# A change to a kernel

A Trainium2 kernel in raw Bass. Each change is traced through the code before it is run; then its result is given, and at the end why.

## The inputs

From the reference program:

~~~python
kernel_name = 'mk_adj_resnorm_d1_adj_512_bc9177'
_drawn_inputs = setup_inputs
def setup_inputs(seed: int = 0):
    np.random.seed(seed)
    _w = jnp.asarray
    def _rec_inputs():
        import jax
        import jax.numpy as jnp
        _gk = jax.random.key(seed)
        x = 7.22e-05 + 1 * jax.random.normal(jax.random.fold_in(_gk, 1), (16, 1024, 512), jnp.float32)
        _w = (1.0 + jnp.arange(1024, dtype=jnp.float32)) ** -0.5
        _w = _w / _w.mean()
        _pij = jnp.clip(0.00390625 * _w[:, None] * _w[None, :], 0.0, 1.0)
        _a = jax.random.uniform(jax.random.fold_in(_gk, 2), (16, 1024, 1024)) < _pij
        adj = _a.astype(jnp.int32)
        return x, adj
    x, adj = _rec_inputs()
    def _L0_gnn_setup():
        import jax, jax.numpy as jnp
        import numpy as np
        EMBED_DIM = 512
        N_HEADS = 8
        HEAD_DIM = EMBED_DIM // N_HEADS
        NEG_INF = -1000000000.0
        key = jax.random.key(seed)
        ks = jax.random.split(key, 10)
        bs, n_agents = (64, 256)
        inputs = jax.random.normal(ks[0], (bs, n_agents, EMBED_DIM), dtype=jnp.float32)
        adj = jax.random.randint(ks[1], (bs, n_agents, n_agents), 0, 2, dtype=jnp.int32)
        s = 1.0 / np.sqrt(EMBED_DIM)
        Wq = jax.random.normal(ks[2], (EMBED_DIM, EMBED_DIM), dtype=jnp.float32) * s
        Wk = jax.random.normal(ks[3], (EMBED_DIM, EMBED_DIM), dtype=jnp.float32) * s
        Wv = jax.random.normal(ks[4], (EMBED_DIM, EMBED_DIM), dtype=jnp.float32) * s
        Wo = jax.random.normal(ks[5], (EMBED_DIM, EMBED_DIM), dtype=jnp.float32) * s
        bq = jnp.zeros((EMBED_DIM,), jnp.float32)
        bk = jnp.zeros((EMBED_DIM,), jnp.float32)
        bv = jnp.zeros((EMBED_DIM,), jnp.float32)
        bo = jnp.zeros((EMBED_DIM,), jnp.float32)
        return {'inputs': inputs, 'adj': adj, 'Wq': Wq, 'bq': bq, 'Wk': Wk, 'bk': bk, 'Wv': Wv, 'bv': bv, 'Wo': Wo, 'bo': bo}
    _L0_gnn_all = _L0_gnn_setup()
    _L0_gnn_in = {k: v for k, v in _L0_gnn_all.items() if k in ('Wq', 'bq', 'Wk', 'bk', 'Wv', 'bv', 'Wo', 'bo', )}
    del _L0_gnn_all
    return {
        "x": x,
        "adj": adj,
        "L0_gnn_Wq": _L0_gnn_in["Wq"],
        "L0_gnn_bq": _L0_gnn_in["bq"],
        "L0_gnn_Wk": _L0_gnn_in["Wk"],
        "L0_gnn_bk": _L0_gnn_in["bk"],
        "L0_gnn_Wv": _L0_gnn_in["Wv"],
        "L0_gnn_bv": _L0_gnn_in["bv"],
        "L0_gnn_Wo": _L0_gnn_in["Wo"],
        "L0_gnn_bo": _L0_gnn_in["bo"],
    }
def setup_inputs(seed=0):
    import zlib
    import numpy as np
    out = dict(_drawn_inputs(seed))
    spreads = {'L0_gnn_bq': (0.0, 0.348),
     'L0_gnn_bk': (0.0, 0.8),
     'L0_gnn_bv': (0.0, 0.1),
     'L0_gnn_bo': (0.0, 0.1)}
    factors = {}
    for name, (base, spread) in spreads.items():
        noise = np.random.default_rng([zlib.crc32(name.encode()), seed]).standard_normal(out[name].shape)
        drawn = base * np.exp(spread * noise) if base else spread * noise
        out[name] = jnp.asarray(drawn.astype(out[name].dtype))
    for name, factor in factors.items():
        out[name] = (out[name] * factor).astype(out[name].dtype)
    return out
~~~

## The kernel

This version passes the check below. Parts that the changes do not touch are left out, as marked.

~~~python
import concourse.bass as bass
from concourse import mybir
from contextlib import ExitStack
F32 = mybir.dt.float32
F32R = mybir.dt.float32r
BF16 = mybir.dt.bfloat16
I32 = mybir.dt.int32
ALU = mybir.AluOpType
ACT = mybir.ActivationFunctionType
P = 128
BATCH, N, D = 16, 1024, 512
HEADS = 8
HD = D // HEADS
PAIRS = HEADS // 2
# ... lines 15 to 20 stand in the diff
TERMS = ((0, 0), (0, 1), (1, 0))
QH, QL, KH, KL = 0, 1, 2, 3
def until(engine, sem, r, per, count):
    if not isinstance(r, int):
        engine.wait_ge(sem, r * per + count)
    elif r * per + count > 0:
        engine.wait_ge(sem, r * per + count)
def one(b):
    return slice(b, b + 1) if isinstance(b, int) else bass.ds(b, 1)
def project(nc, xt, wq, bq, wk, bk, wv, bv, qk_all, v_all):
    ROUND = 2
    ROUNDS = BATCH // ROUND
    QK_ITEMS, V_ITEMS = 2 * PAIRS, QT // 2
    PER_HALF = QK_ITEMS + V_ITEMS
    ITEMS = 2 * PER_HALF
    BANKS = 8
    QK_RING, V_RING = 4, 2
    with ExitStack() as ctx:
        def sb(name, shape, dt):
            return ctx.enter_context(nc.sbuf_tensor(name, shape, dt))
        def sem(name):
            return ctx.enter_context(nc.semaphore(name))
        w_raw = sb("w_raw", [P, KD, D], F32)
        w_hi = sb("w_hi", [P, 3, KD, D], F32R)
        w_lo = sb("w_lo", [P, 3, KD, D], F32R)
        bias_qk = sb("bias_qk", [P, 2, PAIRS], F32)
        bias_v = sb("bias_v", [P, D], F32)
        x_raw = sb("x_raw", [P, KD, N], F32)
        xt_hi = sb("xt_hi", [P, 2, KD, N], F32R)
        xt_lo = sb("xt_lo", [P, 2, KD, N], F32R)
        out_qk = sb("out_qk", [P, QK_RING, 2, HALF], F32R)
        out_v = sb("out_v", [P, V_RING, D], F32)
        bank = [ctx.enter_context(nc.psum_tensor(f"bank{n}", [P, HALF], F32)) for n in range(BANKS)]
        w_in = sem("w_in")
        bias_in = sem("bias_in")
        w_hi_done = sem("w_hi_done")
        w_lo_done = sem("w_lo_done")
        x_in = [sem(f"x_raw_in{n}") for n in range(2)]
# ... lines 59 to 64 left out
        v_out = [sem(f"v_out{n}") for n in range(V_RING)]
        block = ctx.enter_context(nc.Block())
        def kind(n):
            half, m = n // PER_HALF, n % PER_HALF
            if m < QK_ITEMS:
                return half, (m // PAIRS, m % PAIRS), None
            return half, None, half * V_ITEMS + m - QK_ITEMS
# ... lines 72 to 75 left out
        def all_batches(engine, batch):
            for par in range(ROUND):
                batch(0, par)
            with engine.Fori(1, ROUNDS) as r:
                for par in range(ROUND):
                    batch(r, par)
        @block.sync
        def _(sp):
            def load_x(r, par):
                b = r * ROUND + par
                for half in range(2):
                    cols = slice(half * HALF, (half + 1) * HALF)
                    until(sp, x_split, r, 2 * ROUND, 2 * par + half - 1)
                    sp.nop(nofuse=True)
                    sp.dma_start(x_raw[:, :, cols],
                                 xt[one(b), :, cols].rearrange("o (k p) n -> p (o k) n", p=P)
                                 ).then_inc(x_in[half], 16)
            def load_w(n, w):
                if n:
                    sp.wait_ge(w_lo_done, n)
                sp.dma_start(w_raw[:, :, :], w.rearrange("(k p) n -> p k n", p=P)).then_inc(w_in, 16)
            def store(r, par, n):
                b = r * ROUND + par
                half, qk, tile = kind(n)
                until(sp, emptied, r, ROUND * ITEMS, par * ITEMS + n + 1)
                sp.nop(nofuse=True)
                if qk:
                    which, pair = qk
                    ring = qk_count(n) % QK_RING
                    sp.dma_start(qk_all[one(b), pair, :, 2 * which:2 * which + 2, half * HALF:(half + 1) * HALF]
# ... lines 106 to 113 stand in the diff
                    with nc.allow_non_contiguous_dma(reason="512 bias values, once"):
                        for n, v in enumerate((bq, bk)):
                            sp.dma_start(bias_qk[:, n, :], v.rearrange("(g p) -> p g", p=P)).then_inc(bias_in, 16)
                    sp.dma_start(bias_v[:, :], bv.rearrange("(a n) -> a n", a=1).to_broadcast([P, D])
                                 ).then_inc(bias_in, 16)
                    for n, w in enumerate((wq, wk, wv)):
                        load_w(n, w)
                for n in range(ITEMS):
                    if n == 1 and par == 0:
                        load_x(r, 1)
                    if n == 1 and par == 1:
                        load_x(r + 1, 0)
                    store(r, par, n)
            for par in range(ROUND):
                batch(0, par)
            with sp.Fori(1, ROUNDS - 1) as r:
                for par in range(ROUND):
                    batch(r, par)
            r = ROUNDS - 1
            for n in range(ITEMS):
                if n == 1:
                    load_x(r, 1)
                store(r, 0, n)
            for n in range(ITEMS):
                store(r, 1, n)
# ... lines 139 to 145 stand in the diff
                terms = [(a, b, k) for a, b in TERMS for k in range(KD)]
                for n, (a, b, k) in enumerate(terms):
                    lhs, rhs = parts(a, b, k)
                    last = nc.tensor.matmul(out, lhs, rhs, start=n == 0, stop=n == len(terms) - 1)
                last.then_inc(filled, 1)
            x, w = (xt_hi, xt_lo), (w_hi, w_lo)
            def batch(r, par):
                for n in range(ITEMS):
                    half, qk, tile = kind(n)
                    if n % PER_HALF == 0:
                        until(pe, x_split, r, 2 * ROUND, 2 * par + half + 1)
                    if r is 0 and par == 0 and half == 0 and n in (0, PAIRS, QK_ITEMS):
                        pe.wait_ge(w_lo_done, 1 + n // PAIRS)
                    until(pe, emptied, r, ROUND * ITEMS, par * ITEMS + n - BANKS + 1)
                    out = bank[n % BANKS][:, :]
                    if qk:
                        which, pair = qk
                        product(out, lambda i, j, k: (w[i][:, which, k, pair * P:(pair + 1) * P],
                                                      x[j][:, par, k, half * HALF:(half + 1) * HALF]))
# ... lines 165 to 168 left out
        def _(act):
            def split_x(r, par, half):
                until(act, x_in[half], r, 16 * ROUND, 16 * (par + 1))
                until(act, filled, r, ROUND * ITEMS, (par - 2) * ITEMS + (half + 1) * PER_HALF)
                cols = slice(half * HALF, (half + 1) * HALF)
                nc.scalar.activation(xt_hi[:, par, :, cols], x_raw[:, :, cols], ACT.Copy).then_inc(x_hi_done, 1)
            def high(r, par, n):
                half, qk, tile = kind(n)
                if not qk:
                    return
                which, pair = qk
                m = qk_count(n)
                until(act, qk_out[m % QK_RING], r, 16 * ROUND * 2 * QK_ITEMS // QK_RING,
                      16 + 16 * ((par * 2 * QK_ITEMS + m) // QK_RING))
                until(act, filled, r, ROUND * ITEMS, par * ITEMS + n + 1)
                nc.scalar.activation(out_qk[:, m % QK_RING, 0, :], bank[n % BANKS][:, :], ACT.Identity,
                                     bias=bias_qk[:, which, pair:pair + 1]).then_inc(high_done, 1)
            def batch(r, par, last=False):
                if r is 0 and par == 0:
                    split_x(0, 0, 0)
                    for n in range(3):
                        act.wait_ge(w_in, 16 * (n + 1))
                        nc.scalar.activation(w_hi[:, n, :, :], w_raw[:, :, :], ACT.Copy).then_inc(w_hi_done, 1)
                        if n == 0:
                            split_x(0, 0, 1)
                    act.wait_ge(bias_in, 48)
                for n in range(ITEMS):
                    high(r, par, n)
                    if n % PER_HALF == 3 and not last:
                        split_x(r if par == 0 else r + 1, 1 - par, n // PER_HALF)
            for par in range(ROUND):
                batch(0, par)
            with act.Fori(1, ROUNDS - 1) as r:
                for par in range(ROUND):
                    batch(r, par)
            batch(ROUNDS - 1, 0)
            batch(ROUNDS - 1, 1, last=True)
        @block.vector
        def _(dve):
# ... lines 208 to 214 stand in the diff
                nc.vector.tensor_tensor(xt_lo[:, par, :, cols], x_raw[:, :, cols],
                                        xt_hi[:, par, :, cols].bitcast(F32), ALU.subtract).then_inc(x_split, 1)
            def empty(r, par, n):
                half, qk, tile = kind(n)
                if qk:
                    which, pair = qk
                    m = qk_count(n)
                    until(dve, high_done, r, ROUND * 2 * QK_ITEMS, par * 2 * QK_ITEMS + m + 1)
                    nc.vector.scalar_tensor_tensor(out=out_qk[:, m % QK_RING, 1, :], in0=bank[n % BANKS][:, :],
                                                   scalar=bias_qk[:, which, pair:pair + 1],
# ... lines 225 to 232 stand in the diff
            def batch(r, par, last=False):
                if r is 0 and par == 0:
                    split_x(0, 0, 0)
                    for n in range(3):
                        dve.wait_ge(w_hi_done, n + 1)
                        nc.vector.tensor_tensor(w_lo[:, n, :, :], w_raw[:, :, :], w_hi[:, n, :, :].bitcast(F32),
                                                ALU.subtract).then_inc(w_lo_done, 1)
                        if n == 0:
                            split_x(0, 0, 1)
                    dve.wait_ge(bias_in, 48)
                for n in range(ITEMS):
                    empty(r, par, n)
                    if n % PER_HALF == 3 and not last:
                        split_x(r if par == 0 else r + 1, 1 - par, n // PER_HALF)
            for par in range(ROUND):
                batch(0, par)
            with dve.Fori(1, ROUNDS - 1) as r:
                for par in range(ROUND):
                    batch(r, par)
            batch(ROUNDS - 1, 0)
# ... lines 253 to 278 stand in the diff
        with engine.Fori(1, LAST) as r:
            for t in range(STEPS):
                slot(r, t)
        for t in range(STEPS + TAIL):
# ... lines 283 to 331 stand in the diff
        masks_made = sem("masks_made")
        scored = sem("scored")
        masked = sem("masked")
# ... lines 335 to 347 stand in the diff
        var_done = sem("var_done")
        std_done = sem("std_done")
        finished = sem("finished")
        z_free = [sem(f"z_free{n}") for n in range(Z_RING)]
        block = ctx.enter_context(nc.Block())
        def rows_of(t, b, q):
# ... lines 354 to 372 stand in the diff
                sp.dma_start(adj_in[:, n % 2, :], rows_of(adj, r + n // QT, n % QT)).then_inc(adj_in_done[n % 2], 16)
            def load_x(r, o):
                until(sp, summed, r, QT, o - 1)
                sp.nop(nofuse=True)
                sp.dma_start(x_res[:, o % 2, :], rows_of(x, r + o // QT, o % QT)).then_inc(x_in[o % 2], 16)
            def store(r, o):
                until(sp, finished, r, QT, o + 1)
# ... lines 380 to 433 stand in the diff
                until(pool, finished, r, QT, o)
                pool.nop(nofuse=True)
                nc.gpsimd.tensor_scalar(var_eps[:, :], mean_var[:, o % Z_RING, 1:2], LN_EPS, None,
                                        ALU.add).then_inc(var_done, 1)
                nc.gpsimd.tensor_scalar(neg_mean[:, :], mean_var[:, o % Z_RING, 0:1], -1.0, None,
                                        ALU.mult).then_inc(var_done, 1)
                until(pool, var_done, r, 2 * QT, 2 * (o + 1))
                nc.gpsimd.tensor_tensor(inv_std[:, :], var_eps[:, :], half_power[:, :], ALU.pow).then_inc(std_done, 1)
                until(pool, std_done, r, QT, o + 1)
# ... lines 443 to 465 stand in the diff
                    for n, (a, b) in enumerate(TERMS):
# ... lines 467 to 529 stand in the diff
                until(act, masked, r, TILES, 2 * t + head + 1)
# ... lines 531 to 632 stand in the diff
        'L0_gnn_Wo', 'L0_gnn_bo']
def kernel(**inputs):
    import numpy as _np
    import concourse.bacc as _bacc
    from concourse import mybir as _mybir
    from concourse.bass_utils import run_bass_kernel_spmd as _run
    inputs = dict(inputs)
    inputs['x_t'] = _np.swapaxes(_np.asarray(inputs['x']), 1, 2)
    nc = _bacc.Bacc("TRN2", target_bir_lowering=False, num_devices=1)
    arrays, args = {}, []
    for name in _INS:
        a = _np.ascontiguousarray(inputs[name])
        arrays[f"in_{name}_dram"] = a
        args.append(nc.dram_tensor(f"in_{name}_dram", a.shape, _mybir.dt.from_np(a.dtype), kind="ExternalInput").ap())
    out = nc.dram_tensor("out_0_dram", (BATCH, N, D), _mybir.dt.float32, kind="ExternalOutput").ap()
# ... lines 648 to 650 left out
~~~

## The check

Each version is built for the chip and then run in the instruction-level simulator with its race detector on. The run must end, and the outputs must be finite and agree with the reference within bounds. A version can fail by a data race, a semaphore race, a deadlock, NaN or inf, wrong values, a read of memory that it has not written, or a refusal by the build. The simulator fills memory that was never written with NaN and refuses most reads of bytes that still belong to an earlier tile.

## Change 1, to the kernel above

~~~diff
--- before.py
+++ after.py
@@ -15,6 +15,9 @@
 KD = D // P
 QT = N // P
 HALF = 512
+BLK = 32
+KB = P // BLK
+FJ = N // BLK
 SCALE = HD ** -0.5
 MASKED = -1e30
 LN_EPS = 1e-5
@@ -106,8 +109,10 @@
                                  .rearrange("o p w n -> p (o w) n"),
                                  out_qk[:, ring, :, :].bitcast(F32)).then_inc(qk_out[ring], 16)
                 else:
-                    sp.dma_start(v_all[one(b), tile * P:(tile + 1) * P, :].rearrange("o p n -> p (o n)"),
-                                 out_v[:, tile % V_RING, :]).then_inc(v_out[tile % V_RING], 16)
+                    for a in range(KB):
+                        sp.dma_start(v_all[one(b), :, :, KB * tile + a, :].rearrange("o g c d -> c (o g) d"),
+                                     out_v[a * BLK:(a + 1) * BLK, tile % V_RING, :].rearrange("c (g d) -> c g d", g=PAIRS)
+                                     ).then_inc(v_out[tile % V_RING], 16)
             def batch(r, par):
                 if isinstance(r, int) and par == 0:
                     load_x(r, 0)
@@ -139,7 +144,7 @@
             for n in range(QK_RING):
                 sp.wait_ge(qk_out[n], 16 + BATCH * 2 * QK_ITEMS // QK_RING * 16)
             for n in range(V_RING):
-                sp.wait_ge(v_out[n], 16 + BATCH * QT // V_RING * 16)
+                sp.wait_ge(v_out[n], KB * 16 + BATCH * QT // V_RING * KB * 16)
         @block.tensor
         def _(pe):
             def product(out, parts):
@@ -208,7 +213,7 @@
             for n in range(QK_RING):
                 dve.nop().then_inc(qk_out[n], 16)
             for n in range(V_RING):
-                dve.nop().then_inc(v_out[n], 16)
+                dve.nop().then_inc(v_out[n], KB * 16)
             def split_x(r, par, half):
                 until(dve, x_hi_done, r, 2 * ROUND, 2 * par + half + 1)
                 cols = slice(half * HALF, (half + 1) * HALF)
@@ -225,8 +230,8 @@
                                                    in1=out_qk[:, m % QK_RING, 0, :].bitcast(F32),
                                                    op0=ALU.add, op1=ALU.subtract).then_inc(emptied, 1)
                 else:
-                    until(dve, v_out[tile % V_RING], r, 16 * ROUND * QT // V_RING,
-                          16 + 16 * ((par * QT + tile) // V_RING))
+                    until(dve, v_out[tile % V_RING], r, KB * 16 * ROUND * QT // V_RING,
+                          KB * 16 + KB * 16 * ((par * QT + tile) // V_RING))
                     until(dve, filled, r, ROUND * ITEMS, par * ITEMS + n + 1)
                     nc.vector.tensor_tensor(out_v[:, tile % V_RING, :], bank[n % BANKS][:, :], bias_v[:, :],
                                             ALU.add).then_inc(emptied, 1)
@@ -253,26 +258,23 @@
             batch(ROUNDS - 1, 1, last=True)
 def attend(nc, x, adj, wo, bo, qk_all, v_all, out):
     FIRST, LAST = 0, BATCH - 1
-    STEPS = PAIRS * QT
+    HALVES = 2
+    T = 4
+    UNITS = HALVES * PAIRS
+    STEPS = UNITS * T
     TILES = 2 * STEPS
-    UNIT = 2
-    PARTS = 4
-    UNITS = STEPS // UNIT
-    PU = QT // UNIT
-    CH = UNIT * P
-    AHEAD = 3
-    TAIL = 16
-    RING = 4
-    Z_RING = 4
-    WO_SLOT = 8
+    CHUNKS = ((0, 11), (11, 22), (22, FJ))
+    NC = len(CHUNKS)
+    AHEAD = 2
+    RING = 2
+    Z_RING = 2
+    TAIL = 26
     def out_slot(o):
-        return o // QT * STEPS + 30 + 11 * (o % QT) // 7
-    def mask_slot(n):
-        return 3 * QT - 1 + n
+        return o // T * (STEPS // HALVES) + 23 + T * (o % T)
     def outs_of(r, t, shift=0):
         return [o for o in range(-QT if r is not FIRST else 0, QT) if out_slot(o) + shift == t]
     def masks_of(r, t, shift=0):
-        return [n for n in range(QT) if mask_slot(n) + shift == t] if r is not LAST else []
+        return [n for n in range(QT if r is not LAST else QT // HALVES) if T * n + 1 + shift == t]
     def rounds(engine, slot):
         for t in range(-AHEAD, STEPS):
             slot(FIRST, t)
@@ -283,49 +285,52 @@
             slot(LAST, t)
     def there(r, n, per):
         return not (r is FIRST and n < 0) and not (r is LAST and n >= per)
+    def q_tile(t):
+        t %= STEPS
+        return t // (T * PAIRS) * T + t % T
     with ExitStack() as ctx:
         def sb(name, shape, dt):
             return ctx.enter_context(nc.sbuf_tensor(name, shape, dt))
-        def pb(name, shape, dt):
-            return ctx.enter_context(nc.psum_tensor(name, shape, dt))
         def sem(name):
             return ctx.enter_context(nc.semaphore(name))
         wo_hi = sb("wo_hi", [P, PAIRS, D], F32R)
         wo_lo = sb("wo_lo", [P, PAIRS, D], F32R)
-        bias_o = sb("bias_o", [P, D], F32)
-        ident = sb("ident", [P, P], F32)
-        qk = sb("qk", [P, 2, 4, N], F32R)
-        v_pair = sb("v_pair", [P, 2, QT, P], F32)
+        bias_pad = sb("bias_pad", [P, D], F32R)
+        ones = sb("ones", [P, P], F32R)
+        q_part = sb("q_part", [P, 2, 2, T * P], F32R)
+        k_part = sb("k_part", [P, 2, 2, N], F32R)
+        v_block = sb("v_block", [P, FJ, P], F32)
         adj_in = sb("adj_in", [P, 2, N], I32)
         mask = sb("mask", [P, QT, N], BF16)
         prob = sb("prob", [P, RING, 2, N], F32)
         neg_max = sb("neg_max", [P, RING, 2], F32)
         row_sum = sb("row_sum", [P, RING, 2], F32)
         row_inv = sb("row_inv", [P, RING, 2], F32)
-        prob_t = sb("prob_t", [P, 2, QT, 2, CH], F32)
-        att_hi = sb("att_hi", [P, PAIRS, N], F32R)
-        att_lo = sb("att_lo", [P, PAIRS, N], F32R)
+        neg_one = sb("neg_one", [P, 2], F32)
+        prob_t = sb("prob_t", [P, 2, 2, FJ, T, BLK], F32)
+        att = sb("att", [P, HALVES, PAIRS, T * P], F32)
+        att_hi = sb("att_hi", [P, 2, PAIRS, P], F32R)
+        att_lo = sb("att_lo", [P, 2, PAIRS, P], F32R)
         x_res = sb("x_res", [P, 2, D], F32)
         z = sb("z", [P, Z_RING, D], F32)
-        wo_raw = z
         stats = sb("stats", [P, 6], F32)
         mean_var = sb("mean_var", [P, Z_RING, 2], F32)
         half_power = sb("half_power", [P, 1], F32)
         var_eps = sb("var_eps", [P, 1], F32)
         neg_mean = sb("neg_mean", [P, 1], F32)
         inv_std = sb("inv_std", [P, 1], F32)
-        score = [pb(f"score{n}", [P, N], F32) for n in range(2)]
-        turned = [pb(f"turned{n}", [P, HALF], F32) for n in range(2)]
-        mixed = pb("mixed", [P, HALF], F32)
-        outp = pb("outp", [P, HALF], F32)
+        wo_raw = att[:, 0, :, :]
+        bias_raw = att[:, 1, 0, :]
+        score = [ctx.enter_context(nc.psum_tensor(f"score{n}", [P, N], F32)) for n in range(2)]
+        mixed = ctx.enter_context(nc.psum_tensor("mixed", [P, KB, HALF], F32))
+        outp = mixed[:, 0, :]
         wo_in = sem("wo_in")
         bias_in = sem("bias_o_in")
+        consts = sem("consts")
         wo_hi_done = sem("wo_hi_done")
         wo_lo_done = sem("wo_lo_done")
-        ident_zero = sem("ident_zero")
-        ident_done = sem("ident_done")
         qk_in = [sem(f"qk_in{n}") for n in range(2)]
-        v_in = [sem(f"v_in{n}") for n in range(2)]
+        v_in = [sem(f"v_in{n}") for n in range(NC)]
         adj_in_done = [sem(f"adj_in_done{n}") for n in range(2)]
         x_in = [sem(f"x_in{n}") for n in range(2)]
         edges_made = sem("edges_made")
@@ -335,13 +340,13 @@
         exped = sem("exped")
         inverted = sem("inverted")
         normed = sem("normed")
-        transposed = sem("transposed")
-        kept = [sem("kept_low"), sem("kept_high")]
-        mixed_done = sem("mixed_done")
+        turned = sem("turned")
+        part_mixed = sem("part_mixed")
+        att_kept = sem("att_kept")
         att_hi_done = sem("att_hi_done")
-        att_done = sem("att_done")
+        att_lo_done = sem("att_lo_done")
         projected = sem("projected")
-        biased = sem("biased")
+        clipped = sem("clipped")
         summed = sem("summed")
         stat_done = sem("stat_done")
         ready = sem("ready")
@@ -354,19 +359,25 @@
             return t[one(b), q * P:(q + 1) * P, :].rearrange("o p n -> p (o n)")
         @block.sync
         def _(sp):
-            def load_qk(r, g):
-                until(sp, scored, r, STEPS, (g - 1) * QT)
+            def load_qk(r, u):
+                b, half, g = r + u // UNITS, u % UNITS // PAIRS, u % PAIRS
+                until(sp, scored, r, STEPS, (u - 1) * T)
                 sp.nop(nofuse=True)
-                sp.dma_start(qk[:, g % 2, :, :].bitcast(F32),
-                             qk_all[one(r + g // PAIRS), g % PAIRS, :, :, :].rearrange("o p w n -> p (o w) n")
-                             ).then_inc(qk_in[g % 2], 16)
-            def load_v(r, g):
-                until(sp, mixed_done, r, UNITS, (g - 1) * PU)
+                sp.dma_start(q_part[:, u % 2, :, :].bitcast(F32),
+                             qk_all[one(b), g, :, QH:QL + 1, half * T * P:(half + 1) * T * P]
+                             .rearrange("o p w n -> p (o w) n")).then_inc(qk_in[u % 2], 16)
+                sp.dma_start(k_part[:, u % 2, :, :].bitcast(F32),
+                             qk_all[one(b), g, :, KH:KL + 1, :].rearrange("o p w n -> p (o w) n")
+                             ).then_inc(qk_in[u % 2], 16)
+            def load_v(r, u, c):
+                b, g = r + u // UNITS, u % PAIRS
+                lo, hi = CHUNKS[c]
+                until(sp, part_mixed, r, UNITS * NC, (u - 1) * NC + c + 1)
                 sp.nop(nofuse=True)
-                cols = slice(g % PAIRS * P, (g % PAIRS + 1) * P)
-                sp.dma_start(v_pair[:, g % 2, :, :],
-                             v_all[one(r + g // PAIRS), :, cols].rearrange("o (t p) d -> p (o t) d", p=P)
-                             ).then_inc(v_in[g % 2], 16)
+                for i in range(KB):
+                    sp.dma_start(v_block[i * BLK:(i + 1) * BLK, lo:hi, :],
+                                 v_all[one(b), g, :, lo:hi, :].rearrange("o c j d -> c (o j) d")
+                                 ).then_inc(v_in[c], 16)
             def load_adj(r, n):
                 until(sp, masks_made, r, QT, n - 1)
                 sp.nop(nofuse=True)
@@ -380,54 +391,67 @@
                 sp.nop(nofuse=True)
                 sp.dma_start(rows_of(out, r + o // QT, o % QT), z[:, o % Z_RING, :]).then_inc(z_free[o % Z_RING], 16)
             load_qk(FIRST, 0)
-            for n in range(QT):
+            sp.dma_start(wo_raw, wo.rearrange("(g p) n -> p g n", p=P)).then_inc(wo_in, 16)
+            sp.dma_start(bias_raw, bo.rearrange("(a n) -> a n", a=1).to_broadcast([P, D])).then_inc(bias_in, 16)
+            for n in range(T):
                 load_adj(FIRST, n)
-                if n == 3:
-                    load_v(FIRST, 0)
+            for c in range(NC):
+                load_v(FIRST, 0, c)
             load_qk(FIRST, 1)
-            sp.dma_start(wo_raw[:, :, :], wo.rearrange("(g p) n -> p g n", p=P)).then_inc(wo_in, 16)
-            sp.dma_start(bias_o[:, :], bo.rearrange("(a n) -> a n", a=1).to_broadcast([P, D])).then_inc(bias_in, 16)
-            load_v(FIRST, 1)
             def slot(r, t):
-                g = (t + 10) // QT
-                if (t + 10) % QT == 0 and there(r, g, PAIRS) and not (r is FIRST and g < 2):
-                    load_qk(r, g)
-                g = (t + 6) // QT
-                if (t + 6) % QT == 0 and there(r, g, PAIRS) and not (r is FIRST and g < 2):
-                    load_v(r, g)
+                if (t + 6) % T == 0:
+                    u = (t + 6) // T
+                    if there(r, u, UNITS) and not (r is FIRST and u < 2):
+                        load_qk(r, u)
+                if (t - 1) % T < NC:
+                    u, c = (t - 1) // T, (t - 1) % T
+                    if there(r, u, UNITS) and not (r is FIRST and u < 1):
+                        load_v(r, u, c)
                 for n in masks_of(r, t, -3):
-                    load_adj(r, QT + n)
-                for o in outs_of(r, t, -3):
+                    load_adj(r, T + n)
+                for o in outs_of(r, t, -2):
                     load_x(r, o)
-                for o in outs_of(r, t, 3):
+                for o in outs_of(r, t, 6):
                     store(r, o)
             rounds(sp, slot)
             for n in range(Z_RING):
                 sp.wait_ge(z_free[n], 16 + BATCH * QT // Z_RING * 16)
         @block.gpsimd
         def _(pool):
-            nc.gpsimd.memset(ident[:, :], 0.0).then_inc(ident_zero, 1)
-            pool.wait_ge(ident_zero, 1)
-            nc.gpsimd.affine_select(out=ident[:, :], in_=ident[:, :], compare_op=ALU.not_equal, fill=1.0,
-                                    base=0, pattern=[[-1, P]], channel_multiplier=1).then_inc(ident_done, 1)
-            nc.gpsimd.memset(half_power[:, :], -0.5).then_inc(ident_done, 1)
+            nc.gpsimd.memset(bias_pad[:, :].bitcast(F32), 0.0).then_inc(consts, 1)
+            nc.gpsimd.memset(ones[:, :].bitcast(F32), 1.0).then_inc(consts, 1)
+            nc.gpsimd.memset(half_power[:, :], -0.5).then_inc(consts, 1)
+            nc.gpsimd.memset(neg_one[:, :], -1.0).then_inc(consts, 1)
             def make_mask(r, n):
-                until(pool, adj_in_done[n % 2], r, QT // 2 * 16, QT // 2 * 16 + (n // 2 + 1) * 16)
-                until(pool, masked, r, TILES, 2 * ((PAIRS - 1) * QT + n + 1))
+                until(pool, adj_in_done[n % 2], r, QT // 2 * 16, (T + n) // 2 * 16 + 16)
+                until(pool, masked, r, TILES, TILES // HALVES * (n // T))
                 pool.nop(nofuse=True)
-                nc.gpsimd.tensor_scalar(mask[:, n, :], adj_in[:, n % 2, :], 1.0, 0.0, ALU.min, ALU.max
-                                        ).then_inc(edges_made, 1)
+                m = mask[:, (T + n) % QT, :]
+                nc.gpsimd.tensor_scalar(m, adj_in[:, n % 2, :], 1.0, 0.0, ALU.min, ALU.max).then_inc(edges_made, 1)
                 until(pool, edges_made, r, QT, n + 1)
                 pool.nop(nofuse=True)
-                nc.gpsimd.tensor_scalar(mask[:, n, :], mask[:, n, :], -MASKED, MASKED, ALU.mult, ALU.add
-                                        ).then_inc(masks_made, 1)
+                nc.gpsimd.tensor_scalar(m, m, -MASKED, MASKED, ALU.mult, ALU.add).then_inc(masks_made, 1)
             def normalise(r, t, head):
                 if head == 0:
+                    until(pool, exped, r, TILES, 2 * (t + 1))
+                    nc.gpsimd.tensor_tensor(row_inv[:, t % RING, :], row_sum[:, t % RING, :], neg_one[:, :], ALU.pow
+                                            ).then_inc(inverted, 1)
                     until(pool, inverted, r, STEPS, t + 1)
                     pool.nop(nofuse=True)
+                inv = row_inv[:, t % RING, head:head + 1]
                 part = prob[:, t % RING, head, :]
-                nc.gpsimd.tensor_scalar(part, part, row_inv[:, t % RING, head:head + 1], 1.0,
-                                        ALU.mult, ALU.mult).then_inc(normed, 1)
+                nc.gpsimd.tensor_scalar(part, part, inv, 1.0, ALU.mult, ALU.mult).then_inc(normed, 1)
+            def split_low(r, o):
+                until(pool, att_hi_done, r, QT, o + 1)
+                q = o % QT
+                nc.gpsimd.tensor_tensor(att_lo[:, o % 2, :, :], att[:, q // T, :, q % T * P:(q % T + 1) * P],
+                                        att_hi[:, o % 2, :, :].bitcast(F32), ALU.subtract).then_inc(att_lo_done, 1)
+            def add_x(r, o):
+                zo = z[:, o % Z_RING, :]
+                until(pool, clipped, r, QT, o + 1)
+                until(pool, x_in[o % 2], r, QT // 2 * 16, (o // 2 + 1) * 16)
+                pool.nop(nofuse=True)
+                nc.gpsimd.tensor_tensor(zo, zo, x_res[:, o % 2, :], ALU.add).then_inc(summed, 1)
             def finish(r, o):
                 zo = z[:, o % Z_RING, :]
                 until(pool, ready, r, QT, o + 1)
@@ -443,23 +467,26 @@
                 pool.nop(nofuse=True)
                 nc.gpsimd.tensor_scalar(zo, zo, neg_mean[:, :], inv_std[:, :], ALU.add, ALU.mult
                                         ).then_inc(finished, 1)
-            pool.wait_ge(ident_done, 2)
+            pool.wait_ge(consts, 4)
             def slot(r, t):
-                if there(r, t + AHEAD - 2, STEPS):
+                if there(r, t + 1, STEPS):
                     for head in range(2):
-                        normalise(r, t + AHEAD - 2, head)
+                        normalise(r, t + 1, head)
+                for o in outs_of(r, t, -1):
+                    split_low(r, o)
                 for o in outs_of(r, t, 1):
+                    add_x(r, o)
+                for o in outs_of(r, t, 4):
                     finish(r, o)
                 for n in masks_of(r, t):
                     make_mask(r, n)
             rounds(pool, slot)
         @block.tensor
         def _(pe):
-            pe.wait_ge(ident_done, 2)
             def scores(r, t):
-                g, q = t // QT, t % QT
-                if q == 0:
-                    until(pe, qk_in[g % 2], r, PAIRS // 2 * 16, (g // 2 + 1) * 16)
+                u = t // T
+                if t % T == 0:
+                    until(pe, qk_in[u % 2], r, UNITS // 2 * 32, (u // 2 + 1) * 32)
                 until(pe, masked, r, TILES, 2 * t)
                 for half in range(2):
                     cols = slice(half * HALF, (half + 1) * HALF)
@@ -467,63 +494,48 @@
                         for head in range(2):
                             rows = slice(head * HD, (head + 1) * HD)
                             last = nc.tensor.matmul(score[head][:, cols],
-                                                    qk[rows, g % 2, QH + a, q * P:(q + 1) * P],
-                                                    qk[rows, g % 2, KH + b, cols],
+                                                    q_part[rows, u % 2, a, t % T * P:(t % T + 1) * P],
+                                                    k_part[rows, u % 2, b, cols],
                                                     start=n == 0, stop=n == len(TERMS) - 1)
                 last.then_inc(scored, 1)
-            def turn(r, t, head):
-                m = 2 * t + head
-                until(pe, normed, r, TILES, m + 1)
-                for half in range(2):
-                    until(pe, kept[half], r, TILES, m)
-                    for n in range(4):
-                        k = half * 4 + n
-                        last = nc.tensor.transpose(turned[half][:, n * P:(n + 1) * P],
-                                                   prob[:, t % RING, head, k * P:(k + 1) * P], ident[:, :])
-                    last.then_inc(transposed, 1)
-            def mix(r, u, part):
-                g = u // PU
-                if part == 0:
-                    if u % PU == 0:
-                        until(pe, v_in[g % 2], r, PAIRS // 2 * 16, (g // 2 + 1) * 16)
-                    for half in range(2):
-                        until(pe, kept[half], r, TILES, (u + 1) * 2 * UNIT)
-                    until(pe, att_done, r, UNITS, u)
-                for k in range(QT // PARTS * part, QT // PARTS * (part + 1)):
-                    for head in range(2):
-                        rows = slice(head * HD, (head + 1) * HD)
-                        last = nc.tensor.matmul(mixed[rows, 0:CH], v_pair[:, g % 2, k, rows],
-                                                prob_t[:, u % 2, k, head, :], start=k == 0, stop=k == QT - 1)
-                if part == PARTS - 1:
-                    last.then_inc(mixed_done, 1)
+            def mix(r, u, c):
+                until(pe, v_in[c], r, UNITS * KB * 16, (u + 1) * KB * 16)
+                if c == 0:
+                    until(pe, turned, r, TILES, (u + 1) * 2 * T)
+                    until(pe, att_kept, r, UNITS, u)
+                for j in range(*CHUNKS[c]):
+                    for i in range(KB):
+                        rows = slice(i * BLK, (i + 1) * BLK)
+                        for head in range(2):
+                            cols = slice(head * HD, (head + 1) * HD)
+                            last = nc.tensor.matmul(mixed[cols, i, 0:T * BLK], v_block[rows, j, cols],
+                                                    prob_t[rows, u % 2, head, j, :, :].rearrange("p t r -> p (t r)"),
+                                                    start=j == 0, stop=j == FJ - 1)
+                last.then_inc(part_mixed, 1)
             def project_out(r, o):
-                q = o % QT
                 if r is FIRST and o == 0:
-                    pe.wait_ge(wo_lo_done, 1)
-                until(pe, att_done, r, UNITS, o // QT * UNITS + (PAIRS - 1) * PU + q // UNIT + 1)
-                until(pe, biased, r, QT, o)
-                att, w = (att_hi, att_lo), (wo_hi, wo_lo)
+                    pe.wait_ge(wo_lo_done, 2)
+                until(pe, att_lo_done, r, QT, o + 1)
+                until(pe, att_kept, r, UNITS, out_slot(o) // T)
+                att_part, w = (att_hi, att_lo), (wo_hi, wo_lo)
+                nc.tensor.matmul(outp, ones[:, :], bias_pad[:, :], start=True, stop=False)
                 terms = [(a, c, g) for a, c in TERMS for g in range(PAIRS)]
                 for n, (a, c, g) in enumerate(terms):
-                    last = nc.tensor.matmul(outp[:, :], att[a][:, g, q * P:(q + 1) * P], w[c][:, g, :],
-                                            start=n == 0, stop=n == len(terms) - 1)
+                    last = nc.tensor.matmul(outp, att_part[a][:, o % 2, g, :], w[c][:, g, :],
+                                            start=False, stop=n == len(terms) - 1)
                 last.then_inc(projected, 1)
             def slot(r, t):
-                u = t // UNIT - 1
                 if there(r, t + AHEAD, STEPS):
                     scores(r, t + AHEAD)
-                for head in range(2):
-                    if t >= 0 and there(r, t, STEPS):
-                        turn(r, t, head)
-                    if there(r, u, UNITS):
-                        mix(r, u, t % UNIT * 2 + head)
+                u, c = t // T - 1, t % T
+                if c < NC and there(r, u, UNITS):
+                    if c == 0:
+                        for o in outs_of(r, t, 1):
+                            until(pe, clipped, r, QT, o + 1)
+                    mix(r, u, c)
                 for o in outs_of(r, t):
                     project_out(r, o)
             rounds(pe, slot)
-        def turned_out(half, t, head):
-            return prob_t[:, t // UNIT % 2, half * 4:half * 4 + 4, head, t % UNIT * P:(t % UNIT + 1) * P]
-        def att_part(att, u):
-            return att[:, u // PU % PAIRS, u % PU * CH:(u % PU + 1) * CH]
         @block.scalar
         def _(act):
             def exponential(r, t, head):
@@ -531,102 +543,101 @@
                 part = prob[:, t % RING, head, :]
                 nc.scalar.activation(part, part, ACT.Exp, bias=neg_max[:, t % RING, head:head + 1], scale=-1.0,
                                      accum_out=row_sum[:, t % RING, head:head + 1]).then_inc(exped, 1)
-            def keep_low(r, t, head):
-                until(act, transposed, r, 2 * TILES, 2 * (2 * t + head) + 1)
-                if t % UNIT == 0 and head == 0:
-                    until(act, mixed_done, r, UNITS, t // UNIT - 1)
-                nc.scalar.activation(turned_out(0, t, head), turned[0][:, :].rearrange("p (k n) -> p k n", k=4),
-                                     ACT.Copy).then_inc(kept[0], 1)
-            def att_high(r, u):
-                until(act, mixed_done, r, UNITS, u + 1)
-                if u % UNITS < PU:
-                    until(act, projected, r, QT, u // UNITS * QT + UNIT * (u % PU + 1) - QT)
-                nc.scalar.activation(att_part(att_hi, u), mixed[:, 0:CH], ACT.Copy).then_inc(att_hi_done, 1)
+            def keep_att(r, u):
+                half, g = u % UNITS // PAIRS, u % PAIRS
+                if r is FIRST and u == 0:
+                    act.wait_ge(wo_lo_done, 2)
+                until(act, part_mixed, r, UNITS * NC, (u + 1) * NC)
+                if g == 0:
+                    until(act, att_lo_done, r, QT, (u // PAIRS - 1) * T)
+                nc.scalar.activation(att[:, half, g, :].rearrange("p (t i r) -> p i t r", t=T, i=KB),
+                                     mixed[:, :, 0:T * BLK].rearrange("p i (t r) -> p i t r", t=T),
+                                     ACT.Copy).then_inc(att_kept, 1)
+            def split_high(r, o):
+                until(act, att_kept, r, UNITS, (o // T + 1) * PAIRS)
+                until(act, projected, r, QT, o - 1)
+                q = o % QT
+                nc.scalar.activation(att_hi[:, o % 2, :, :], att[:, q // T, :, q % T * P:(q % T + 1) * P],
+                                     ACT.Copy).then_inc(att_hi_done, 1)
+            def clip(r, o):
+                until(act, projected, r, QT, o + 1)
+                until(act, z_free[o % Z_RING], r, QT // Z_RING * 16, (o // Z_RING + 1) * 16)
+                nc.scalar.activation(z[:, o % Z_RING, :], outp, ACT.Relu).then_inc(clipped, 1)
+            act.wait_ge(wo_in, 16)
+            act.wait_ge(bias_in, 16)
+            act.wait_ge(consts, 4)
+            nc.scalar.activation(wo_hi[:, :, :], wo_raw, ACT.Copy).then_inc(wo_hi_done, 1)
+            for p in (0, BLK):
+                nc.scalar.activation(bias_pad[p:p + 1, :], bias_raw[p:p + 1, :], ACT.Copy).then_inc(wo_hi_done, 1)
             def slot(r, t):
-                u = t // UNIT - 2
-                if t % UNIT == 0 and there(r, u, UNITS):
-                    att_high(r, u)
-                for head in range(2):
-                    if there(r, t + AHEAD - 1, STEPS):
-                        exponential(r, t + AHEAD - 1, head)
-                    if t >= 0 and there(r, t, STEPS):
-                        keep_low(r, t, head)
-                if r is FIRST and t == WO_SLOT:
-                    act.wait_ge(wo_in, 16)
-                    nc.scalar.activation(wo_hi[:, :, :], wo_raw[:, :, :], ACT.Copy).then_inc(wo_hi_done, 1)
+                if there(r, t + 1, STEPS):
+                    exponential(r, t + 1, 0)
+                u = t // T - 1
+                if t % T == NC and there(r, u, UNITS):
+                    keep_att(r, u)
+                for o in outs_of(r, t, 1):
+                    clip(r, o)
+                if there(r, t + 1, STEPS):
+                    exponential(r, t + 1, 1)
+                for o in outs_of(r, t, -1):
+                    split_high(r, o)
             rounds(act, slot)
         @block.vector
         def _(dve):
+            for n in range(Z_RING):
+                dve.nop().then_inc(z_free[n], 16)
             def first_mask(n):
                 dve.wait_ge(adj_in_done[n % 2], (n // 2 + 1) * 16)
                 nc.vector.tensor_scalar(mask[:, n, :], adj_in[:, n % 2, :], 0.0, MASKED,
                                         ALU.is_le, ALU.mult).then_inc(masks_made, 1)
             def mask_and_max(r, t, head):
-                q = t % QT
                 if head == 0:
-                    if r is FIRST and t < QT:
+                    if r is FIRST and t < T:
                         first_mask(t)
-                    if t % STEPS < QT:
-                        until(dve, masks_made, r, QT, t // STEPS * QT + q + 1)
+                    if t // T % PAIRS == 0:
+                        until(dve, masks_made, r, QT, t // STEPS * QT + q_tile(t) + 1)
                     until(dve, scored, r, STEPS, t + 1)
-                until(dve, transposed, r, 2 * TILES, 2 * (2 * (t - RING) + head + 1))
+                until(dve, turned, r, TILES, 2 * (t - RING) + head + 1)
                 dve.nop(nofuse=True)
                 nc.vector.tensor_tensor_reduce(out=prob[:, t % RING, head, :], in0=score[head][:, :],
-                                               in1=mask[:, q, :], scale=-SCALE, scalar=3e38,
+                                               in1=mask[:, q_tile(t), :], scale=-SCALE, scalar=3e38,
                                                op0=ALU.add, op1=ALU.min,
                                                accum_out=neg_max[:, t % RING, head:head + 1]).then_inc(masked, 1)
-            def invert(r, t):
-                until(dve, exped, r, TILES, 2 * (t + 1))
-                nc.vector.reciprocal(row_inv[:, t % RING, :], row_sum[:, t % RING, :]).then_inc(inverted, 1)
-            def keep_high(r, t, head):
-                until(dve, transposed, r, 2 * TILES, 2 * (2 * t + head + 1))
-                if t % UNIT == 0 and head == 0:
-                    until(dve, mixed_done, r, UNITS, t // UNIT - 1)
-                nc.vector.tensor_copy(turned_out(1, t, head), turned[1][:, :].rearrange("p (k n) -> p k n", k=4)
-                                      ).then_inc(kept[1], 1)
-            def att_low(r, u):
-                until(dve, att_hi_done, r, UNITS, u + 1)
-                nc.vector.tensor_tensor(att_part(att_lo, u), mixed[:, 0:CH], att_part(att_hi, u).bitcast(F32),
-                                        ALU.subtract).then_inc(att_done, 1)
-            def add_norm(r, o):
+            def turn(r, t, head):
+                until(dve, normed, r, TILES, 2 * t + head + 1)
+                u = t // T
+                if t % T == 0 and head == 0:
+                    until(dve, part_mixed, r, UNITS * NC, (u - 1) * NC)
+                nc.vector.transpose(prob_t[:, u % 2, head, :, t % T, :],
+                                    prob[:, t % RING, head, :].rearrange("p (j c) -> p j c", j=FJ)
+                                    ).then_inc(turned, 1)
+            def moments(r, o):
                 zo = z[:, o % Z_RING, :]
-                if r is FIRST and o == 0:
-                    dve.wait_ge(bias_in, 16)
-                until(dve, projected, r, QT, o + 1)
-                until(dve, z_free[o % Z_RING], r, QT // Z_RING * 16, (o // Z_RING + 1) * 16)
-                nc.vector.tensor_tensor(zo, outp[:, :], bias_o[:, :], ALU.add).then_inc(biased, 1)
-                until(dve, biased, r, QT, o + 1)
-                until(dve, x_in[o % 2], r, QT // 2 * 16, (o // 2 + 1) * 16)
-                nc.vector.scalar_tensor_tensor(out=zo, in0=zo, scalar=0.0, in1=x_res[:, o % 2, :],
-                                               op0=ALU.max, op1=ALU.add).then_inc(summed, 1)
                 until(dve, summed, r, QT, o + 1)
                 nc.vector.bn_stats(out=stats[:, :], in_=zo).then_inc(stat_done, 1)
                 until(dve, stat_done, r, QT, o + 1)
                 dve.nop(nofuse=True)
                 nc.vector.bn_aggr(out=mean_var[:, o % Z_RING, :], in_=stats[:, :]).then_inc(ready, 1)
-            for n in range(Z_RING):
-                dve.nop().then_inc(z_free[n], 16)
             def slot(r, t):
-                u = t // UNIT - 2
-                if there(r, t + AHEAD - 2, STEPS):
-                    invert(r, t + AHEAD - 2)
-                if t % UNIT == 0 and there(r, u, UNITS):
-                    att_low(r, u)
                 for head in range(2):
-                    if there(r, t + AHEAD, STEPS):
-                        mask_and_max(r, t + AHEAD, head)
+                    if there(r, t + 1, STEPS):
+                        mask_and_max(r, t + 1, head)
+                if r is FIRST and t == -1:
+                    dve.wait_ge(wo_hi_done, 3)
+                    nc.vector.tensor_tensor(wo_lo[:, :, :], wo_raw, wo_hi[:, :, :].bitcast(F32),
+                                            ALU.subtract).then_inc(wo_lo_done, 1)
+                    nc.vector.tensor_tensor(bias_pad[BLK:BLK + 1, :], bias_raw[BLK:BLK + 1, :],
+                                            bias_pad[BLK:BLK + 1, :].bitcast(F32), ALU.subtract
+                                            ).then_inc(wo_lo_done, 1)
+                for head in range(2):
                     if t >= 0 and there(r, t, STEPS):
-                        keep_high(r, t, head)
-                if r is FIRST and t == WO_SLOT:
-                    dve.wait_ge(wo_hi_done, 1)
-                    nc.vector.tensor_tensor(wo_lo[:, :, :], wo_raw[:, :, :], wo_hi[:, :, :].bitcast(F32),
-                                            ALU.subtract).then_inc(wo_lo_done, 1)
-                for o in outs_of(r, t):
-                    add_norm(r, o)
+                        turn(r, t, head)
+                for o in outs_of(r, t, 3):
+                    moments(r, o)
             rounds(dve, slot)
 def build(nc, x, xt, adj, wq, bq, wk, bk, wv, bv, wo, bo, out):
     qk_all = nc.dram_tensor("qk_all", (BATCH, PAIRS, P, 4, N), F32, kind="Internal").ap()
-    v_all = nc.dram_tensor("v_all", (BATCH, N, D), F32, kind="Internal").ap()
+    v_all = nc.dram_tensor("v_all", (BATCH, PAIRS, BLK, FJ, P), F32, kind="Internal").ap()
     project(nc, xt, wq, bq, wk, bk, wv, bv, qk_all, v_all)
     attend(nc, x, adj, wo, bo, qk_all, v_all, out)
 _INS = ['x', 'x_t', 'adj', 'L0_gnn_Wq', 'L0_gnn_bq', 'L0_gnn_Wk', 'L0_gnn_bk', 'L0_gnn_Wv', 'L0_gnn_bv',
~~~

### Trace

1. Hunks in order.
- Constants: adds `BLK = 32`, `KB = 4`, `FJ = 32`.
- `project` store: a V tile goes out in four 32-partition DMAs into the new `v_all` layout, on `v_out`.
- `project` tail, vector priming and `empty`: `v_out` counts scale by `KB`.
- `attend` constants: `T = 4`, `UNITS = 8`, `STEPS = 32`, `TILES = 64`, `AHEAD = 2`, rings of 2, `TAIL = 26`, new `out_slot` and `masks_of`.
- Buffers: `q_part`, `k_part`, `v_block`, `att`, `bias_pad`, `ones`, `neg_one`; `mixed` of four banks, `outp` aliasing its bank 0; new semaphores.
- sync: `load_qk`, `load_v` by chunk, new slots for `load_adj`, `load_x` and `store`.
- gpsimd: constants, masks four tiles ahead, inversion by `pow`, `split_low`, `add_x`.
- tensor: `turn` removed, `mix` on 32-row tiles, `project_out` with a bias matmul.
- scalar: `keep_att`, `split_high`, `clip`. vector: 32x32 transposes, `moments`. `v_all` gets a new shape.

2. Do the V stores and loads agree? The store puts `out_v[a*BLK:(a+1)*BLK, ...]` at `KB * tile + a`, so key 128*tile + 32*a + c lands at j = 4*tile + a, row c. Source and destination are both [32, 4, 128]. `load_v` puts row c of block j on partition i*32 + c for each i. The counts are 64 per tile, primed by 64; tile 0 waits for 64, tile 2 for 128, and the last wait is 64 + 64*64 = 4160. This equals the increments. The Trainium skill does not say a largest semaphore value.

3. Space. The large SBUF buffers per partition: 16384 for `wo_hi` and `wo_lo`, 2048 + 512, 8192 + 16384 for Q and K, 16384 for V, 8192 for `adj_in`, 16384 for `mask`, 16384 for `prob`, 65536 for `prob_t`, 16384 for `att`, 8192 for its parts, 4096 + 4096 for `x_res` and `z`. The sum is 199168 bytes, against about 208 KiB = 212992. PSUM: two scores of two banks and `mixed` of four make eight. Both fit.

4. Is the block arithmetic right? The vector transpose works on 32x32 blocks (the Trainium skill, VectorE page). So `prob_t[32i + c, .., j, t, r]` holds query 32i + r of step t and key 32j + c. The matmul contracts c on rows 32i.., sums over j, and writes `mixed[cols, i, 0:128]`. `keep_att` reads `p i t r` and writes it to `(t i r)`, which is query order. The values agree.

5. Bank hazards in `mix`? Row tile i writes bank i only, so no two row tiles of `mix` share a bank. The two heads write partitions 0-63 and 64-127, so each `start` clears only its own quadrants, by the PSUM page of the Trainium skill. The scalar read of four banks in one instruction is allowed on trn2.

6. Bias path. `bias_pad` is zeroed, the scalar engine writes rows 0 and 32 after `consts` reaches 4, and the vector engine turns row 32 into the low part. With all ones as weights the sum over rows is high + low. `project_out` waits for `wo_lo_done` 2. `keep_att` for unit 0 waits for the same value before it overwrites `wo_raw`. These bytes are written before they are read.

7. Q and K slots. Unit u waits for `scored` (u-1)*4, so unit u-2 has been read. Its two DMAs bring 32, and `scores` waits for (u//2 + 1)*32 plus 128 a round. Unit 8, met at t = 30 of round 0, waits for 160, the fifth load of slot 0. `load_v` for u waits until chunk c of u-1 is mixed. Both are ordered.

8. Masks: how often is each adjacency tile loaded? `masks_of` gives n where `T * n + 1 + shift == t`. `make_mask` uses shift 0, at t = 1, 5, ..., 29. The loads use `for n in masks_of(r, t, -3): load_adj(r, T + n)`, so they come at t = 4n - 2: n = 0 at -2, n = 1 at 2, n = 7 at 26.
   In the first round t starts at `-AHEAD` = -2, so n = 0 is met and tiles 4 to 11 are loaded after the initial 0 to 3. The loop `with engine.Fori(1, LAST) as r: for t in range(STEPS)` starts at 0. Could n = 0 of round 1 be issued at t = 30 of round 0 instead? That would need n = 8, and n runs over `range(QT)`, 0 to 7. So tile 8r + 4 is never loaded for r >= 1; the first missing one is 12.

9. Follow round 1. Even tiles use `adj_in_done[0]`. Tiles 0, 2, 4, 6, 8, 10 give 96. `make_mask(1, 0)` on gpsimd waits for 64 + (4 + 0)//2*16 + 16 = 112. Can a later even load supply the missing 16? The next is tile 14 (n = 2, t = 6), and `load_adj` first waits for `masks_made` 8 + 6 - 1 = 13. The masks made so far are 4 by the vector engine and 8 by gpsimd, 12 in all; the thirteenth is the very `make_mask(1, 0)` that waits. Tile 13, on the odd semaphore, needs only 12 and goes ahead without helping. gpsimd and sync then wait on each other, and the other engines stop behind `normed` and `att_lo_done`.

10. A second count, in the tail. `project_out` waits for `att_kept` at r*8 + `out_slot(o) // T`. For o = 4 in the last round, out_slot is 16 + 23 = 39 and 39 // 4 = 9, so the wait is for 120 + 9 = 129. `keep_att` runs 7 times in the first round (u = 0 to 6), 8 times in each of 14 rounds, and 9 times in the last (u = -1 to 7): 128. This wait could never pass either, although the run does not get that far.

11. Does a race come before round 1? `outp` shares bank 0 with `mix`. At t = 23 `project_out` waits for `att_kept` 5, which is unit 4's copy-out, and at t = 24 `mix` waits for `clipped` of that output. `prob` slot t % 2 is rewritten only after `turned` of step t-2 for the same head. `mask` slot (4+n) % 8 waits for `masked` of the half that last used it. `att` halves are guarded by `att_lo_done`. `att_hi` and `att_lo` slots wait for `projected` o-1 through `split_high`. Nothing unordered shows.

12. Could the first round itself stop? At slot 0, `scores` for step 2 needs `masked` 4, which the vector engine gives in its slot 0. Its transposes need `normed` of step 0, issued on gpsimd in slot -1 after both exponentials. The first round runs through.

13. Weighing. The missing load of step 8 is met first, in round 1, and it is certain on every schedule; the count of 129 is a second certain stop. The remaining doubt is a refusal by the build, for example of the fp32 vector transpose on a three-dimensional pattern or of the fp32r constants set through a bitcast, which the Trainium skill does not rule out. The forecast is a deadlock: gpsimd waits for 112 on `adj_in_done[0]`, which holds 96.

Verdict before the run: it deadlocks (chance of passing: 2 in 100).

### Result

The version failed with a semaphore race.

~~~text
SemaphoreRace: Pool (I-4567) increments semaphore 132:masks_made from 4 to 5 and is not ordered after DVE (I-14684)'s wait for it >= 4, which can be met by DVE (I-14681) (incremented it to 4) and also by this update: on hardware the wait may pass after either.
~~~

## Trying a fix

Pool's I-4567, `make_mask(FIRST, 0)`, raises `masks_made` from 4 to 5; DVE's I-14684 waits for 4, and DVE's I-14681, the fourth `first_mask`, supplies the fourth count. The change replaced Pool's `masked` wait of 50 by `TILES // HALVES * (n // T)`, zero here. Its adjacency wait of 48 needs tile 4, whose load waits for only 3 masks. Pool is thus ordered after neither DVE's wait nor its fourth increment. A Pool wait for `T` masks supplies that order, and later Pool masks follow it. Two hidden stops, steps 8 and 10, are mended too: tile 12's load and the count of 129. In the tail no `mix` remains to wait for `clipped`, so `project_out` takes that wait itself before it overwrites `outp`.

~~~diff
--- before.py
+++ after.py
@@ -408,5 +408,5 @@
                     if there(r, u, UNITS) and not (r is FIRST and u < 1):
                         load_v(r, u, c)
-                for n in masks_of(r, t, -3):
+                for n in masks_of(r, t, -1):
                     load_adj(r, T + n)
                 for o in outs_of(r, t, -2):
@@ -425,4 +425,6 @@
             def make_mask(r, n):
                 until(pool, adj_in_done[n % 2], r, QT // 2 * 16, (T + n) // 2 * 16 + 16)
+                if r is FIRST and n == 0:
+                    pool.wait_ge(masks_made, T)
                 until(pool, masked, r, TILES, TILES // HALVES * (n // T))
                 pool.nop(nofuse=True)
@@ -517,5 +519,6 @@
                     pe.wait_ge(wo_lo_done, 2)
                 until(pe, att_lo_done, r, QT, o + 1)
-                until(pe, att_kept, r, UNITS, out_slot(o) // T)
+                until(pe, att_kept, r, UNITS, min(out_slot(o) // T, UNITS))
+                until(pe, clipped, r, QT, o)
                 att_part, w = (att_hi, att_lo), (wo_hi, wo_lo)
                 nc.tensor.matmul(outp, ones[:, :], bias_pad[:, :], start=True, stop=False)
~~~

Pool's fifth count now follows all four DVE counts. DVE reaches `first_mask(3)` in slot 2 with `normed` of step 1 from Pool's slot 0, so the wait closes no cycle. Loads at t = 4n run in every round, one slot before their mask; the copy-out wait stops at 128. `clipped` concerns the previous output, issued three slots earlier. No space is added. Remaining risk lies in later rounds and final values, which the first failure left unrun. Chance of passing: 77 in 100.

The patched version passed the check.

The run confirms that the three patched places together pass the check; the patched version was not run on a chip. The patch cures the race, giving up the overlap of Pool's first mask with `first_mask(3)`. No hunk ran alone: the `clipped` wait may be redundant, since `clip` precedes the next `split_high` on the scalar queue. "In the tail no `mix` remains" holds only from t = 35; unit 7's runs at t = 32 to 34.

## Why change 1 failed

An increment that a wait for at least a count did not count is safe when it is ordered after the wait, or after the increments that the wait counted; the message applies this rule. The starting kernel gave the first kind of order: `until(pool, masked, r, TILES, 2 * ((PAIRS - 1) * QT + n + 1))` held gpsimd back until long after the vector engine's waits for its own masks.

A chip could be harmed too (not run). `load_adj` of tile 5 waits for `masks_made` 4 and could overwrite tile 3 in `adj_in` before `first_mask(3)` reads it. The vector wait could also pass before mask 3 is complete, and by the VectorE page queue order alone does not make a same-engine read-after-write safe.

The trace in hindsight. Step 11 went wrong: "Nothing unordered shows." It checked buffers and the `masked` guard of `mask` slots, but never asked which engines increment `masks_made`. Step 9 even added "4 by the vector engine and 8 by gpsimd", a correct sum, without asking whether an increment of one engine could stand in for one of the other.

Evaluating `TILES // HALVES * (n // T)` at n = 0 beside `until(sp, masks_made, r, QT, n - 1)` at n = 4, the load of tile 4, would have shown gpsimd's first increment and the vector engine's fourth free to swap.

Steps 8, 9 and 10 hold on recount: 96 against 112, and 129 against 128. The patched version removes both stops, by loading at t = 4n, which every round meets, and by capping `out_slot(o) // T` at `UNITS`. Both lie later than the race in the first round. Step 13 ranked the missing load first only because step 11 had closed the race.

To carry over. When a change moves one engine's increments of a shared semaphore earlier or loosens the wait before them, list every engine that increments it and check, for every wait that does not count such an increment, that the increment is ordered after that wait or after the increments that the wait counts.
